# A change to a kernel

A Trainium2 kernel in raw Bass. Each change is traced through the code before it is run; then its result is given, and at the end why.

## The inputs

From the reference program:

~~~python
kernel_name = 'mk_prb_d1_jaxref_r8_855086'
_drawn_inputs = setup_inputs
def setup_inputs(seed: int=0):
    np.random.seed(seed)
    _w = jnp.asarray
    def _L0_attn_setup():
        import jax, jax.numpy as jnp
        import numpy as np
        DIM = 128
        NUM_HEADS = 16
        key = jax.random.key(seed)
        k_x, k_qw, k_qb, k_pw, k_pb = jax.random.split(key, 5)
        x = jax.random.normal(k_x, (2, 256, DIM), dtype=jnp.float32)
        s = 1.0 / np.sqrt(DIM)
        qkv_w = jax.random.uniform(k_qw, (3 * DIM, DIM), minval=-s, maxval=s, dtype=jnp.float32)
        qkv_b = jax.random.uniform(k_qb, (3 * DIM,), minval=-s, maxval=s, dtype=jnp.float32)
        proj_w = jax.random.uniform(k_pw, (DIM, DIM), minval=-s, maxval=s, dtype=jnp.float32)
        proj_b = jax.random.uniform(k_pb, (DIM,), minval=-s, maxval=s, dtype=jnp.float32)
        return {'x': x, 'qkv_w': qkv_w, 'qkv_b': qkv_b, 'proj_w': proj_w, 'proj_b': proj_b}
    _L0_attn_in = _L0_attn_setup()
    def _L0_ffn_setup():
        import jax, jax.numpy as jnp
        import numpy as np
        B, T, D, H, E, TOPK = (2, 256, 128, 512, 8, 2)
        def sq_relu(x):
            return jnp.square(jax.nn.relu(x))
        key = jax.random.key(seed)
        ks = jax.random.split(key, 6)
        s = 0.02
        return {'x': jax.random.normal(ks[0], (B, T, D), dtype=jnp.float32), 'W_router': jax.random.normal(ks[1], (D, E), dtype=jnp.float32) * s, 'W_up': jax.random.normal(ks[2], (E, D, H), dtype=jnp.float32) * s, 'W_down': jax.random.normal(ks[3], (E, H, D), dtype=jnp.float32) * s, 'W_sh_up': jax.random.normal(ks[4], (D, H), dtype=jnp.float32) * s, 'W_sh_down': jax.random.normal(ks[5], (H, D), dtype=jnp.float32) * s}
    _L0_ffn_in = _L0_ffn_setup()
    _d = {'L0_attn_x': _L0_attn_in['x'], 'L0_attn_qkv_w': _L0_attn_in['qkv_w'], 'L0_attn_qkv_b': _L0_attn_in['qkv_b'], 'L0_attn_proj_w': _L0_attn_in['proj_w'], 'L0_attn_proj_b': _L0_attn_in['proj_b'], 'L0_ffn_W_router': _L0_ffn_in['W_router'], 'L0_ffn_W_up': _L0_ffn_in['W_up'], 'L0_ffn_W_down': _L0_ffn_in['W_down'], 'L0_ffn_W_sh_up': _L0_ffn_in['W_sh_up'], 'L0_ffn_W_sh_down': _L0_ffn_in['W_sh_down']}
    _x0 = _d['L0_attn_x']
    _d['L0_attn_x'] = jax.random.normal(jax.random.fold_in(jax.random.key(seed), 1), (16, 256, 128), dtype=_x0.dtype)
    del _x0
    return _d
def setup_inputs(seed=0):
    import zlib
    import numpy as np
    out = dict(_drawn_inputs(seed))
    spreads = {}
    factors = {'L0_ffn_W_router': 3.229, 'L0_ffn_W_up': 3.105, 'L0_ffn_W_down': 2.84}
    for name, (base, spread) in spreads.items():
        noise = np.random.default_rng([zlib.crc32(name.encode()), seed]).standard_normal(out[name].shape)
        drawn = base * np.exp(spread * noise) if base else spread * noise
        out[name] = jnp.asarray(drawn.astype(out[name].dtype))
    for name, factor in factors.items():
        out[name] = (out[name] * factor).astype(out[name].dtype)
    return out
~~~

## The kernel

This version passes the check below. Parts that the changes do not touch are left out, as marked.

~~~python
from contextlib import ExitStack
import concourse.bass as bass
from concourse import mybir
F32 = mybir.dt.float32
F32R = mybir.dt.float32r
I32 = mybir.dt.int32
ALU = mybir.AluOpType
ACT = mybir.ActivationFunctionType
AX_X = mybir.AxisListType.X
P = 128
B, T, D = 16, 256, 128
NH, HD = 16, 8
GROUPS, LANES = 4, 4
TT = T // P
TILES = B * TT
E, H = 8, 512
HC = H // P
FFNS = E + 1
# ... lines 19 to 21 left out
VW = HD + 1
CHUNK = 4
PART = [8, 16, 24]
QLO, KLO = 1, 2
NU = 16
NC = 2
# ... lines 28 to 34 stand in the diff
        def sb(name, shape, dt=F32):
            return ctx.enter_context(nc.sbuf_tensor(name, shape, dt))
        def bank(name):
            return ctx.enter_context(nc.psum_tensor(name, [P, 512], F32))
        def sem(name):
            return ctx.enter_context(nc.semaphore(name))
        X = sb("X", [P, TILES, D])
        xTh = sb("xTh", [P, B * T], F32R)
        xTl = sb("xTl", [P, B * T], F32R)
        Uh = sb("Uh", [P, FFNS, H], F32R)
        Ul = sb("Ul", [P, FFNS, H], F32R)
        Dn = sb("Dn", [P, FFNS, HC, D])
        Wqh = sb("Wqh", [P, 2, GROUPS, P], F32R)
        Wql = sb("Wql", [P, 2, GROUPS, P], F32R)
        wsh = sb("wsh", [P, 3 * D], F32R)
        wsl = sb("wsl", [P, 3 * D], F32R)
        Wp = sb("Wp", [P, D])
        Wr = sb("Wr", [P, E])
        ident = sb("ident", [P, P])
        bias = sb("bias", [P, 20])
        BVP = sb("BVP", [P, 2 * D])
# ... lines 56 to 70 left out
        ys = sb("ys", [P, 2, D])
        G = sb("G", [P, 2, 2 * TT, D])
        xch = sb("xch", [P, 2, T], F32R)
        xcl = sb("xcl", [P, 2, T], F32R)
        xr = sb("xr", [P, 2, TT * D])
        Qd = sb("Qd", [P, GROUPS, T], F32R)
        tmp = sb("tmp", [P, 2, 2, T], F32R)
# ... lines 78 to 80 left out
        PT = sb("PT", [P, 4, 512])
        Mx = sb("Mx", [P, 2, TT, LANES, 2])
        NM = sb("NM", [8, 2, T], F32R)
        OS = sb("OS", [P, 2, 2, T])
        rs = sb("rs", [P, 2, 2 * TT * LANES])
        AN = sb("AN", [P, TT, D])
        AT = sb("AT", [P, T])
        R = sb("R", [P, 2 * T])
        hT = sb("hT", [P, HC, T])
        rows = PT[0:1].rearrange("p a b -> p (a b)")
        ust = OS[:].rearrange("p a b c -> p a (b c)")
        sel = G[:, 0, 0:2, :]
        wst = G[:, 1].rearrange("p a d -> p (a d)")[:, 0:3 * D]
        rr = PT[:, 0:2, :]
        hr = PT[:, 2:4, :].rearrange("p r (c m) -> p r c m", c=HC)
        xs = R[:].rearrange("p (k d) -> p k d", k=4)
        def table(k):
            w = TILES * E
            return Dn[:, LATE:].rearrange("p e c d -> p (e c d)")[:, k * w:k * w + w].rearrange("p (t e) -> p t e", e=E)
# ... lines 100 to 108 stand in the diff
        s_uh = sem("s_uh")
        s_ul = sem("s_ul")
        s_dn = sem("s_dn")
# ... lines 112 to 119 left out
        s_bias = sem("s_bias")
# ... lines 121 to 132 left out
        s_cntr = sem("s_cntr")
        s_tex = sem("s_tex")
        s_pos = sem("s_pos")
        s_scat = [sem("s_scat0"), sem("s_scat1")]
        s_xs = [sem(f"s_xs{c}") for c in range(4)]
        s_xt = sem("s_xt")
# ... lines 139 to 145 left out
        s_ys = sem("s_ys")
# ... lines 147 to 154 left out
        s_s = sem("s_s")
        s_pv = sem("s_pv")
        s_tr = sem("s_tr")
        s_ant = sem("s_ant")
        s_y = sem("s_y")
        s_mt = sem("s_mt")
# ... lines 161 to 166 left out
        s_nm = sem("s_nm")
        s_os = sem("s_os")
        s_at = sem("s_at")
        s_r = sem("s_r")
        s_mx = sem("s_mx")
        s_qk01 = sem("s_qk01")
        s_qk23 = sem("s_qk23")
        s_v = sem("s_v")
        s_rs = sem("s_rs")
        s_nrm = sem("s_nrm")
# ... lines 177 to 179 left out
        s_cmb = sem("s_cmb")
        s_res = sem("s_res")
        s_qb01 = sem("s_qb01")
        s_qb23 = sem("s_qb23")
        s_nmA = sem("s_nmA")
        s_nmB = sem("s_nmB")
        s_out = sem("s_out")
        def wait(eng, s, n):
            if not (isinstance(n, int) and n <= 0):
                eng.wait_ge(s, n)
        def batches(body, eng, after=None, routed=None):
# ... lines 191 to 214 left out
        def finals(b):
            return FINAL.get(b, ()) if isinstance(b, int) else ((b - (ROUTED_AT + 1), 4),)
        block = ctx.enter_context(nc.Block())
        @block.sync
        def _(sp):
# ... lines 220 to 230 left out
            sp.dma_start(Dn[:, 0], w_sdown.rearrange("(c p) d -> p c d", p=P)).then_inc(s_dn0, 16)
            sp.wait_ge(s_qz, 1)
            zero = Qb[:].bitcast(F32).rearrange("p a b c d -> p (a b c d)")[:, 0:NT * D // 2]
            half = NT * P // 2
# ... lines 235 to 237 left out
            sp.wait_ge(s_zero, 32)
            for e in range(LATE - 1):
                sp.dma_start(Dn[:, e + 1], w_down[e].rearrange("(c p) d -> p c d", p=P)).then_inc(s_dn, 16)
            def residual(b, r):
                sp.dma_start(xr[:, r, :].rearrange("p (t d) -> p t d", t=TT),
                             xv[:, bass.ds(b * TT, TT), :]).then_inc(s_xrl[r], 16)
            def spread(n, r, done):
                for q in range(LANES):
                    sp.dma_start(Qb[32 * q:32 * q + 32, r, 2 * n:2 * n + 2, q, :].bitcast(F32),
                                 Qd[32 * q:32 * q + 32, 2 * n:2 * n + 2, :].bitcast(F32)).then_inc(done, 16)
            def maxima(n, r, done):
                for q in range(LANES):
# ... lines 250 to 271 stand in the diff
            def store(c):
                sp.wait_ge(s_fin, c + 1)
                sp.dma_start(ov[:, bass.ds(c * TT, TT), :], X[:, bass.ds(c * TT, TT), :]).then_inc(s_out, 16)
            def routed():
                sp.wait_ge(s_scat[0], 16 * TILES)
                sp.wait_ge(s_scat[1], 16 * TILES)
                sp.wait_ge(s_h, (ROUTED_AT + 2) * NC)
                for j in range(4):
                    sp.dma_start(xs[:, j, :], slots[j * P:j * P + P]).then_inc(s_xs[j], 16)
# ... lines 281 to 292 stand in the diff
                    sp.wait_ge(s_tex, 2)
                    for e in range(LATE - 1, E):
                        sp.dma_start(Dn[:, e + 1], w_down[e].rearrange("(c p) d -> p c d", p=P)).then_inc(s_dn, 16)
            batches(body, sp, after=after, routed=routed)
            store(15)
            sp.wait_ge(s_out, 16 * B)
        @block.gpsimd
        def _(pool):
            nc.gpsimd.memset(ident[:], 0.0).then_inc(s_id, 1)
# ... lines 302 to 322 left out
            def add_bias(b, r):
                pool.wait_ge(s_xrl[r], 16 * (b // 2 + 1))
                x2 = xr[:, r, :].rearrange("p (t d) -> p t d", t=TT)
                nc.gpsimd.tensor_tensor(x2, x2, BVP[:, D:].unsqueeze(1).to_broadcast([P, TT, D]),
                                        ALU.add).then_inc(s_xrb, 1)
            def dispatch(tiles):
                for t in tiles:
# ... lines 330 to 332 left out
                    for k in range(2):
                        pool.indirect_dma_start(
                            out=slots, out_offset=bass.IndirectOffsetOnAxis(ap=pos[:, k, t:t + 1], axis=0),
                            in_=X[:, t, :], in_offset=None).then_inc(s_scat[r], 16)
# ... lines 337 to 347 left out
            pool.wait_ge(s_bias, 1)
            shares = {3: range(4, 8), 4: range(8, 16), 5: range(16, 24), 6: range(24, 32)}
            for b in range(B):
                if b >= 2:
                    pool.wait_ge(s_up, (b - 1) * NC)
                fetch(b, b % 2)
                if b == 3:
                    pool.wait_ge(s_pos, 2)
                    pool.wait_ge(s_zero, 32)
                    dispatch(range(0, 4))
                if b >= 1:
                    add_bias(b - 1, (b - 1) % 2)
                if b in shares:
                    dispatch(shares[b])
                if b == 9:
                    pool.wait_ge(s_yst[0], 8 * NT)
                    pool.wait_ge(s_yst[1], 8 * NT)
                    collect(0)
                    collect(1)
                if b >= 10:
                    collect(b - 8)
            for c in range(8, B):
                collect(c)
                if c == 11:
                    add_bias(B - 1, 1)
        @block.scalar
        def _(act):
            for e in range(FFNS):
                act.wait_ge(s_u[e % 2], 16 * (e // 2 + 1))
                nc.scalar.activation(Uh[:, e, :], ust[:, e % 2, :], ACT.Copy).then_inc(s_uh, 1)
            act.wait_ge(s_stat, 1)
            nc.scalar.activation(nrm[:, 1, :], nrm[:, 0, :], ACT.Sqrt).then_inc(s_sq, 1)
            for c in range(8):
                act.wait_ge(s_xnT, c + 1)
                nc.scalar.activation(xTh[:, 512 * c:512 * c + 512], sbank[c % 2][:], ACT.Copy).then_inc(s_hi, 1)
            act.wait_ge(s_lg, 1)
            nc.scalar.activation(table(0).rearrange("p t e -> p (t e)"), tbank[0][:, 0:TILES * E], ACT.Exp,
                                 scale=-1.0).then_inc(s_sig, 1)
            def ffn(b, k):
                if k in FILL and FILL[k][0] == "up":
# ... lines 388 to 434 stand in the diff
                r = c % 2
                if within(s, 0):
                    act.wait_ge(s_xt, s + 1)
                    wait(act, s_hu, s - 1)
                    nc.scalar.activation(xrh[:, r, :], sbank[0][:, 0:P], ACT.Copy).then_inc(s_xh, 1)
# ... lines 440 to 446 stand in the diff
        def _(dve):
            chain = [0]
            def link(ins):
                chain[0] += 1
                ins.then_inc(s_dve, 1)
                dve.wait_ge(s_dve, chain[0])
# ... lines 453 to 475 left out
            nc.vector.memset(rows[0:1, 1792:1920], 1.0).then_inc(s_rows, 1)
# ... lines 477 to 486 left out
            nc.vector.tensor_scalar(nrm[:, 0, :], mv[:, :, 1], EPS, None, ALU.add).then_inc(s_stat, 1)
            for e in range(FFNS):
                dve.wait_ge(s_uh, e + 1)
                nc.vector.tensor_tensor(Ul[:, e, :], ust[:, e % 2, :], Uh[:, e, :].bitcast(F32), ALU.subtract).then_inc(s_ul, 1)
            dve.wait_ge(s_sq, 1)
            link(nc.vector.reciprocal(nrm[:, 2, :], nrm[:, 1, :]))
            link(nc.vector.tensor_tensor(nrm[:, 3, :], nrm[:, 2, :], nrm[:, 2, :], ALU.mult))
            link(nc.vector.tensor_tensor(nrm[:, 3, :], nrm[:, 3, :], nrm[:, 0, :], ALU.mult))
# ... lines 495 to 505 stand in the diff
                nc.vector.tensor_tensor(xTl[:, cols], sbank[c % 2][:], xTh[:, cols].bitcast(F32),
                                        ALU.subtract).then_inc(s_lo, 1)
# ... lines 508 to 515 left out
            Xf = X[:].rearrange("p t d -> p (t d)")
            def bc(ap):
                return ap.unsqueeze(2).to_broadcast([P, TILES, E])
            def choose():
# ... lines 520 to 537 left out
                nc.vector.tensor_tensor(table(5), table(1), table(2), ALU.add).then_inc(s_M, 1)
                link(nc.vector.tensor_tensor(rm[:, 2, :], rm[:, 0, :], rm[:, 1, :], ALU.add))
                link(nc.vector.tensor_scalar(rm[:, 2, :], rm[:, 2, :], 1e-6, None, ALU.add))
                link(nc.vector.reciprocal(rm[:, 3, :], rm[:, 2, :]))
                for k in range(2):
                    link(nc.vector.tensor_tensor(rm[:, k, :], rm[:, k, :], rm[:, 3, :], ALU.mult))
            def place():
                dve.wait_ge(s_cnt, 1)
# ... lines 546 to 553 stand in the diff
                while step < TILES:
                    nc.vector.tensor_copy(o[:, 0:step], a[:, 0:step])
                    link(nc.vector.tensor_tensor(o[:, step:], a[:, step:], a[:, 0:TILES - step], ALU.add))
                    a, o = o, (tmp_ if o is run else run)
                    step *= 2
                cmp = at.rearrange("p t e -> p (t e)").rearrange("p (e t) -> p e t", e=E)
# ... lines 560 to 585 left out
            def ffn(b, k, q):
                if k not in FILL:
                    return
                kind, n = FILL[k]
                if kind == "up":
                    dve.wait_ge(s_r, b * NC + n + 1)
                    wait(dve, s_dwn, b)
                    nc.vector.tensor_tensor(hT[:, 2 * n:2 * n + 2, :].rearrange("p c m -> p (c m)"), R[:], R[:],
                                            ALU.mult).then_inc(s_h, 1)
                else:
# ... lines 596 to 602 stand in the diff
                    wait(dve, (s_qb01, s_qb23)[n], 64 * b)
# ... lines 604 to 616 stand in the diff
                    AN[:, :, 64 * n:64 * n + 64].rearrange("p q (h d) -> p q h d", d=HD), m[:, :, :, 0:8],
                    rs[:, n, :].rearrange("p (q h) -> p q h", q=TT).unsqueeze(3).to_broadcast([P, TT, 8, HD]),
# ... lines 619 to 660 stand in the diff
                for k in range(2):
                    for t in range(TT):
                        o = Xf[:, bass.ds((c * TT + t) * D, D)]
                        w = rm[:, k, bass.ds(c * TT + t, 1)]
                        ins = nc.vector.scalar_tensor_tensor(out=o, in0=G[:, q, k * TT + t, :], scalar=w, in1=o,
                                                             op0=ALU.mult, op1=ALU.add)
                        if k == 0:
                            ins.then_inc(s_f0, 1)
                    if k == 0:
                        dve.wait_ge(s_f0, (c + 1) * TT)
                ins.then_inc(s_fin, 1)
# ... lines 672 to 676 left out
            def step(s, i, c):
# ... lines 678 to 682 left out
                if within(s, 1):
                    dve.wait_ge(s_hu, s)
                    wait(dve, s_ht, s - 2)
                    nc.vector.tensor_scalar(rr[:, 1 - r, :], tbank[1 - r][:], 0.0, None, ALU.max).then_inc(s_rr, 1)
# ... lines 687 to 693 stand in the diff
        def _(pe):
            pe.wait_ge(s_rows, 1)
            one = rows[0:1, 1792:1793]
# ... lines 697 to 706 stand in the diff
                pe.wait_ge(s_xn, c + 1)
                if c >= 2:
                    pe.wait_ge(s_lo, c - 1)
                for t in range(CHUNK):
                    ins = nc.tensor.transpose(sbank[c % 2][:, t * P:t * P + P], X[:, CHUNK * c + t, :], ident[:])
                ins.then_inc(s_xnT, 1)
            def three(o, lh, ll, rh, rl):
                nc.tensor.matmul(o, lh, rl, start=True, stop=False)
                nc.tensor.matmul(o, ll, rh, start=False, stop=False)
                return nc.tensor.matmul(o, lh, rh, start=False, stop=True)
# ... lines 717 to 726 left out
            pe.wait_ge(s_bias, 1)
# ... lines 728 to 733 left out
            def count():
                pe.wait_ge(s_M, 1)
# ... lines 736 to 742 stand in the diff
                if k not in FILL:
                    return
# ... lines 745 to 781 stand in the diff
                for j in range(SLOTS):
                    if A:
                        if j == 0:
                            pe.wait_ge(s_nmA, 64 * (b + 1))
                        if j == 4:
                            pe.wait_ge(s_nmB, 64 * (b + 1))
                        for u in (2 * j, 2 * j + 1):
                            g, kt, half = u // 4, (u // 2) % 2, u % 2
                            wait(pe, s_e, b * NU + u - 1)
                            nc.tensor.matmul(tbank[u % 2][:], Kd[:, r, g, kt * P:kt * P + P],
# ... lines 792 to 827 stand in the diff
                                pe.wait_ge(s_qb01, 64 * (b + 2))
                            if h == 8:
                                pe.wait_ge(s_qk23, 2 * (b + 1) + 2)
                                pe.wait_ge(s_qb23, 64 * (b + 2))
                            wait(pe, s_mx, (b + 1) * NU + h - 1)
                            for t in range(TT):
                                ins = nc.tensor.matmul(sbank[h % 2][:, t * T:t * T + T],
# ... lines 835 to 886 stand in the diff
                        if j == 0:
                            pe.wait_ge(s_v, b + 1)
                            wait(pe, s_os, 2 * b)
                        if j == 4:
                            pe.wait_ge(s_os, 2 * b + 1)
                        for q in range(LANES):
                            ins = nc.tensor.matmul(obank[32 * q:32 * q + 32, (g % 2) * T:(g % 2) * T + T],
                                                   V[:, r, kt, (4 * g + q) * VW:(4 * g + q) * VW + 32],
# ... lines 895 to 900 stand in the diff
            Dnf = Dn[:].rearrange("p e c d -> p (e c d)")
            def step(s, i, c):
                r = c % 2
                if within(s, 0):
                    pe.wait_ge(s_xs[c % 4], i * 16 + (c // 4 + 1) * 16)
                    wait(pe, s_xl, s)
                    nc.tensor.transpose(sbank[0][:, 0:P], xs[:, c % 4, :], ident[:]).then_inc(s_xt, 1)
                if within(s, 3):
                    j, q = s - 3, 1 - r
                    e = expert(j)
# ... lines 911 to 917 stand in the diff
                    j = s - 2
# ... lines 919 to 925 stand in the diff
                    e = expert(j)
                    pe.wait_ge(s_xl, j + 1)
                    wait(pe, s_rr, j - 1)
                    cols = bass.ds((e + 1) * H, H)
                    three(tbank[q][:], xrh[:, q, :], xrl[:, q, :], Uhf[:, cols], Ulf[:, cols]).then_inc(s_hu, 1)
# ... lines 931 to 937 stand in the diff
                pe.wait_ge(s_ul, FFNS)
                pe.wait_ge(s_dn, 16 * E)
                steps(step, pe)
                pe.wait_ge(s_ys, NT)
            batches(body, pe, after=lambda b: count() if b == 0 else None, routed=routed)
def kernel(L0_attn_x, L0_attn_qkv_w, L0_attn_qkv_b, L0_attn_proj_w, L0_attn_proj_b, L0_ffn_W_router,
# ... lines 944 to 957 left out
    slots = nc.dram_tensor("slots", (NT * P, D), F32, kind="Internal").ap()
# ... lines 959 to 961 left out
~~~

## The check

Each version is built for the chip and then run in the instruction-level simulator with its race detector on. The run must end, and the outputs must be finite and agree with the reference within bounds. A version can fail by a data race, a semaphore race, a deadlock, NaN or inf, wrong values, a read of memory that it has not written, or a refusal by the build. The simulator fills memory that was never written with NaN and refuses most reads of bytes that still belong to an earlier tile. The race detector takes semaphore waits and drains, with what follows from them, as order. Queue order serves between TensorE's matmuls and transposes, except in the row-tile case below; on another engine it does not order a compute instruction's write after an earlier compute instruction's read, whatever the distance. It also counts as data races, when nothing orders them, two engines on one PSUM bank and 32-partition quadrant, reads included; two matmuls from different row tiles of one tiling mode into one bank and quadrant; and two Pool instructions in which different Q7 cores both read or both write the same 16 partitions, the cores being counted from each operand's start partition. A wait on an engine's compute instruction covers its earlier compute instructions. Most reads of SBUF or PSUM bytes last written under another tensor's name are refused, padding included.

## Change 1, to the kernel above

~~~diff
--- before.py
+++ after.py
@@ -28,7 +28,7 @@
 NT = TILES * 2 + E
 LATE = FFNS - 4
 ROUTED_AT = 6
-FILL = {4: ("up", 0), 7: ("up", 1), 14: ("down", 0)}
+FILL = {4: ("up", 0), 8: ("up", 1), 15: ("down", 0)}
 FINAL = {13: ((6, 2), (7, 4), (8, 6)), 14: ((9, 1), (10, 4), (11, 7)), 15: ((12, 3), (13, 6)), 16: ((14, 3),)}
 def build(nc, x, wqkvT, bqkv, wprojT, bproj, w_router, w_up, w_down, w_sup, w_sdown, slots, results, out):
     with ExitStack() as ctx:
@@ -100,9 +100,9 @@
         sbank = [bank("sbank0"), bank("sbank1")]
         tbank = [bank("tbank0"), bank("tbank1")]
         obank = bank("obank")
-        misc = bank("misc")
-        ubank = bank("ubank")
-        ybank = bank("ybank")
+        pbank = bank("pbank")
+        wbank = bank("wbank")
+        fbank = bank("fbank")
         s_x = [sem(f"s_x{c}") for c in range(4)]
         s_w = [sem(f"s_w{c}") for c in range(5)]
         s_u = [sem("s_u0"), sem("s_u1")]
@@ -250,22 +250,21 @@
                     sp.dma_start(Qb[32 * q:32 * q + 1, r, 2 * n:2 * n + 2, q, :].bitcast(F32),
                                  NM[2 * q:2 * q + 2, n, :].bitcast(F32)).then_inc(done, 16)
             def body(b, r, F, A, N, Q, S):
-                if N:
-                    sp.wait_ge(s_qk23, 2 * (b + 1) + 1)
-                    spread(1, 1 - r, s_qb23)
                 if A:
                     sp.wait_ge(s_nm, 2 * b + 2)
                     maxima(1, r, s_nmB)
                 if N:
-                    if F:
-                        sp.wait_ge(s_res, b)
-                    residual(b + 1, 1 - r)
+                    sp.wait_ge(s_qk23, 2 * (b + 1) + 1)
+                    spread(1, 1 - r, s_qb23)
+                    sp.wait_ge(s_nm, 2 * (b + 1) + 1)
+                    maxima(0, 1 - r, s_nmA)
                 if Q:
                     sp.wait_ge(s_qk01, 2 * (b + 2) + 1)
                     spread(0, r, s_qb01)
                 if N:
-                    sp.wait_ge(s_nm, 2 * (b + 1) + 1)
-                    maxima(0, 1 - r, s_nmA)
+                    if F:
+                        sp.wait_ge(s_res, b)
+                    residual(b + 1, 1 - r)
                 if S:
                     for c, _ in finals(b):
                         store(c)
@@ -281,12 +280,18 @@
                 def store_result(j, r):
                     sp.wait_ge(s_ys, j + 1)
                     sp.dma_start(results[bass.ds(j * P, P), :], ys[:, r, :]).then_inc(s_yst[r], 16)
-                with sp.Fori(0, NT // 4 - 1) as i:
+                def load(j, q):
+                    sp.wait_ge(s_xt, j - 3)
+                    sp.dma_start(xs[:, q, :], slots[bass.ds(j * P, P), :]).then_inc(s_xs[q], 16)
+                for j in range(4, 8):
+                    load(j, j % 4)
+                    if j == 7:
+                        store_result(0, 0)
+                with sp.Fori(1, NT // 4 - 1) as i:
                     for q in range(4):
-                        sp.wait_ge(s_xt, i * 4 + q + 1)
-                        sp.dma_start(xs[:, q, :], slots[bass.ds((i * 4 + (q + 4)) * P, P), :]).then_inc(s_xs[q], 16)
-                        store_result(i * 4 + q, q % 2)
-                for j in range(NT - 4, NT):
+                        load(i * 4 + (q + 4), q)
+                        store_result(i * 4 + (q - 3), (q + 1) % 2)
+                for j in range(NT - 7, NT):
                     store_result(j, j % 2)
             def after(b):
                 if b == 0:
@@ -388,47 +393,48 @@
                     n = FILL[k][1]
                     act.wait_ge(s_up, b * NC + n + 1)
                     wait(act, s_h, b * NC + n)
-                    nc.scalar.activation(R[:], ubank[:], ACT.Relu).then_inc(s_r, 1)
+                    nc.scalar.activation(R[:], fbank[:], ACT.Relu).then_inc(s_r, 1)
             def partial(b, r, n, qk, produced, s_t, freed):
                 act.wait_ge(produced, 2 * b + qk + 1)
                 wait(act, freed[0], freed[1])
                 for g in range(2):
-                    ins = nc.scalar.activation(tmp[:, qk, g, :], misc[:, g * T:g * T + T], ACT.Identity,
+                    ins = nc.scalar.activation(tmp[:, qk, g, :], pbank[:, g * T:g * T + T], ACT.Identity,
                                                bias=bias[:, 10 + 4 * qk + 2 * n + g:11 + 4 * qk + 2 * n + g],
                                                scale=bias[:, 8 + qk:9 + qk])
                 ins.then_inc(s_t, 1)
+            def keep_output(b, n):
+                act.wait_ge(s_pv, b * 8 + 4 * n + 4)
+                wait(act, s_tr, 2 * b + n - 1)
+                nc.scalar.activation(OS[:, n], obank[:].rearrange("p (g q) -> p g q", g=2), ACT.Copy).then_inc(s_os, 1)
+            def keep_maxima(b, n, loaded):
+                act.wait_ge(s_mt, 2 * b + n + 1)
+                wait(act, loaded, 64 * b)
+                nc.scalar.activation(NM[:, n, :], wbank[0:8, 0:T], ACT.Copy).then_inc(s_nm, 1)
             def body(b, r, F, A, N, Q, S):
                 for j in range(SLOTS):
-                    if A:
-                        for u in (2 * j, 2 * j + 1):
+                    for u in (2 * j, 2 * j + 1):
+                        if A:
                             act.wait_ge(s_st, b * NU + u + 1)
                             wait(act, s_pv, b * 8 + j - 1)
                             nc.scalar.activation(PT[:, u % 4, :], tbank[u % 2][:], ACT.Exp, scale=SCALE).then_inc(s_e, 1)
+                        if F and u == 0:
+                            keep_output(b - 1, 1)
+                        if A and u == 8:
+                            keep_output(b, 0)
                     if N and j < 2:
                         partial(b + 1, 1 - r, 1, j, s_p23, s_t23, (s_qk01, 2 * (b + 1) + j + 1))
                     if Q and j in (4, 5):
                         partial(b + 2, r, 0, j - 4, s_p01, s_t01, (s_qk23, 2 * (b + 1) + j - 3))
-                    if F and j == 0:
-                        act.wait_ge(s_pv, b * 8)
-                        wait(act, s_tr, 2 * b - 2)
-                        nc.scalar.activation(OS[:, 1], obank[:].rearrange("p (g q) -> p g q", g=2), ACT.Copy).then_inc(s_os, 1)
-                    if A and j == 4:
-                        act.wait_ge(s_pv, b * 8 + 4)
-                        nc.scalar.activation(OS[:, 0], obank[:].rearrange("p (g q) -> p g q", g=2), ACT.Copy).then_inc(s_os, 1)
                     if N:
                         ffn(b + 1, 2 * j)
-                    if A and j == 1:
-                        act.wait_ge(s_mt, 2 * b + 2)
-                        wait(act, s_nmB, 64 * b)
-                        nc.scalar.activation(NM[:, 1, :], misc[0:8, 0:T], ACT.Copy).then_inc(s_nm, 1)
-                    if N and j == 5:
-                        act.wait_ge(s_mt, 2 * (b + 1) + 1)
-                        wait(act, s_nmA, 64 * (b + 1))
-                        nc.scalar.activation(NM[:, 0, :], misc[0:8, 0:T], ACT.Copy).then_inc(s_nm, 1)
-                    if F and j == 2:
+                    if A and j == 0:
+                        keep_maxima(b, 1, s_nmB)
+                    if F and j == 3:
                         act.wait_ge(s_ant, b)
                         wait(act, s_y, b - 1)
-                        nc.scalar.activation(AT[:], misc[:, 0:T], ACT.Copy).then_inc(s_at, 1)
+                        nc.scalar.activation(AT[:], wbank[:, 0:T], ACT.Copy).then_inc(s_at, 1)
+                    if N and j == 4:
+                        keep_maxima(b + 1, 0, s_nmA)
                     if N:
                         ffn(b + 1, 2 * j + 1)
             def step(s, i, c):
@@ -440,7 +446,7 @@
                 if within(s, 2):
                     act.wait_ge(s_ht, s - 1)
                     wait(act, s_yd, s - 3)
-                    nc.scalar.activation(hr[:, r].rearrange("p c m -> p (c m)"), (misc, ubank)[r][:],
+                    nc.scalar.activation(hr[:, r].rearrange("p c m -> p (c m)"), (wbank, fbank)[r][:],
                                          ACT.Square).then_inc(s_hr, 1)
             batches(body, act, routed=lambda: steps(step, act))
         @block.vector
@@ -495,11 +501,11 @@
             link(nc.vector.tensor_scalar(nrm[:, 3, :], nrm[:, 3, :], -0.5, 1.5, ALU.mult, ALU.add))
             link(nc.vector.tensor_tensor(nrm[:, 1, :], nrm[:, 3, :], nrm[:, 2, :], ALU.mult))
             dve.wait_ge(s_bps, 1)
-            link(nc.vector.tensor_copy(bias[:, 0:10], misc[:, 0:10]))
+            link(nc.vector.tensor_copy(bias[:, 0:10], wbank[:, 0:10]))
             for qk in range(2):
                 nc.vector.tensor_scalar(bias[:, 10 + 4 * qk:14 + 4 * qk], bias[:, 4 * qk:4 * qk + 4],
                                         bias[:, 8 + qk:9 + qk], None, ALU.mult)
-            nc.vector.tensor_copy(BVP[:], misc[:, 128:384]).then_inc(s_bias, 1)
+            nc.vector.tensor_copy(BVP[:], wbank[:, 128:384]).then_inc(s_bias, 1)
             def low_part(c):
                 dve.wait_ge(s_hi, c + 1)
                 cols = slice(512 * c, 512 * c + 512)
@@ -546,8 +552,8 @@
                 before, total, run, tmp_, at = table(6), table(7), table(3), table(4), table(0)
                 half = TILES * E
                 nc.vector.memset(cnt[:, 4, :], 0.0)
-                nc.vector.tensor_copy(before.rearrange("p t e -> p (t e)"), ybank[:, 0:half]).then_inc(s_cntr, 1)
-                nc.vector.tensor_copy(total.rearrange("p t e -> p (t e)"), ybank[:, half:2 * half]).then_inc(s_cntr, 1)
+                nc.vector.tensor_copy(before.rearrange("p t e -> p (t e)"), fbank[:, 0:half]).then_inc(s_cntr, 1)
+                nc.vector.tensor_copy(total.rearrange("p t e -> p (t e)"), fbank[:, half:2 * half]).then_inc(s_cntr, 1)
                 dve.wait_ge(s_cntr, 2)
                 a, o = total, run
                 step = 1
@@ -596,7 +602,7 @@
                     dve.wait_ge(s_dwn, b + 1)
                     dve.wait_ge(s_xrb, b + 1)
                     y = xr[:, q, :]
-                    nc.vector.tensor_tensor(y, ybank[:, 0:T], y, ALU.add).then_inc(s_cmb, 1)
+                    nc.vector.tensor_tensor(y, fbank[:, 0:T], y, ALU.add).then_inc(s_cmb, 1)
             def split(b, r, n, qk, s_t, done):
                 dve.wait_ge(s_t, 2 * b + qk + 1)
                 if qk == 0:
@@ -604,13 +610,13 @@
                 for g in range(2):
                     dst = Qd[:, 2 * n + g, :] if qk == 0 else Kd[:, r, 2 * n + g, :]
                     ins = nc.vector.scalar_tensor_tensor(
-                        out=dst, in0=misc[:, g * T:g * T + T], scalar=bias[:, 4 * qk + 2 * n + g:4 * qk + 2 * n + g + 1],
+                        out=dst, in0=pbank[:, g * T:g * T + T], scalar=bias[:, 4 * qk + 2 * n + g:4 * qk + 2 * n + g + 1],
                         in1=tmp[:, qk, g, :].bitcast(F32), op0=ALU.add, op1=ALU.subtract)
                 ins.then_inc(done, 1)
             def normalise(b, n):
                 dve.wait_ge(s_tr, 2 * b + n + 1)
                 wait(dve, s_ant, b)
-                m = misc[:].rearrange("p (q h c) -> p q h c", q=TT, c=32)
+                m = wbank[:].rearrange("p (q h c) -> p q h c", q=TT, c=32)
                 nc.vector.reciprocal(rs[:, n, :].rearrange("p (q h c) -> p q h c", q=TT, c=1), m[:, :, :, 8:9]).then_inc(s_rs, 1)
                 dve.wait_ge(s_rs, 2 * b + n + 1)
                 nc.vector.tensor_tensor(
@@ -619,42 +625,42 @@
                     ALU.mult).then_inc(s_nrm, 1)
             def body(b, r, F, A, N, Q, S):
                 for j in range(SLOTS):
+                    for h in (2 * j, 2 * j + 1):
+                        if N:
+                            dve.wait_ge(s_s, (b + 1) * NU + h + 1)
+                            wait(dve, s_mt, 2 * b + 1 + h // 8)
+                            nc.vector.tensor_reduce(Mx[:, h // 8, :, h % 4, (h // 4) % 2],
+                                                    sbank[h % 2][:].rearrange("p (q k) -> p q k", q=TT), AX_X, ALU.max,
+                                                    negate=True).then_inc(s_mx, 1)
                     if N and j < 2:
                         split(b + 1, 1 - r, 1, j, s_t23, s_qk23)
                     if N and j == 2:
                         dve.wait_ge(s_vps, b + 2)
                         nc.vector.tensor_tensor(
                             V[:, 1 - r, :, 0:NH * VW].rearrange("p t (h c) -> p t h c", c=VW)[:, :, :, 0:HD],
-                            misc[:, 0:2 * D].rearrange("p (t h d) -> p t h d", t=TT, d=HD),
+                            pbank[:, 0:2 * D].rearrange("p (t h d) -> p t h d", t=TT, d=HD),
                             BVP[:, 0:D].rearrange("p (h d) -> p h d", d=HD).unsqueeze(1).to_broadcast([P, TT, NH, HD]),
                             ALU.add).then_inc(s_v, 1)
                     if Q and j in (4, 5):
                         split(b + 2, r, 0, j - 4, s_t01, s_qk01)
-                    for half in range(2):
-                        if N:
-                            h = 2 * j + half
-                            dve.wait_ge(s_s, (b + 1) * NU + h + 1)
-                            wait(dve, s_mt, 2 * (b + 1) - 1 + h // 8)
-                            nc.vector.tensor_reduce(Mx[:, h // 8, :, h % 4, (h // 4) % 2],
-                                                    sbank[h % 2][:].rearrange("p (q k) -> p q k", q=TT), AX_X, ALU.max,
-                                                    negate=True).then_inc(s_mx, 1)
-                        if half == 1:
-                            if S:
-                                for c, at in finals(b):
-                                    if at == j:
-                                        finish(c, c % 2 if isinstance(c, int) else 1 - r)
-                            if F and j == 0:
-                                normalise(b - 1, 1)
-                            if A and j == 4:
-                                normalise(b, 0)
-                            if F and j == 3:
-                                dve.wait_ge(s_y, b)
-                                dve.wait_ge(s_cmb, b)
-                                dve.wait_ge(s_scat[1 - r], (b - 1 - (1 - r)) * 32 + 64)
-                                nc.vector.tensor_tensor(Xf[:, bass.ds((b - 1) * TT * D, TT * D)], misc[:, 0:T],
-                                                        xr[:, 1 - r, :], ALU.add).then_inc(s_res, 1)
-                        if N:
-                            ffn(b + 1, 2 * j + half, 1 - r)
+                    if N:
+                        ffn(b + 1, 2 * j, 1 - r)
+                    if F and j == 1:
+                        normalise(b - 1, 1)
+                    if F and j == 5:
+                        dve.wait_ge(s_y, b)
+                        dve.wait_ge(s_cmb, b)
+                        dve.wait_ge(s_scat[1 - r], (b - 1 - (1 - r)) * 32 + 64)
+                        nc.vector.tensor_tensor(Xf[:, bass.ds((b - 1) * TT * D, TT * D)], wbank[:, 0:T],
+                                                xr[:, 1 - r, :], ALU.add).then_inc(s_res, 1)
+                    if A and j == 6:
+                        normalise(b, 0)
+                    if S:
+                        for c, at in finals(b):
+                            if at == j:
+                                finish(c, c % 2 if isinstance(c, int) else 1 - r)
+                    if N:
+                        ffn(b + 1, 2 * j + 1, 1 - r)
             def finish(c, q):
                 dve.wait_ge(s_res, c + 1)
                 dve.wait_ge(s_G[q], (c // 2 + 1) * 64 if isinstance(c, int) else (c - (0, 1)[q]) * 32 + 64)
@@ -687,7 +693,7 @@
                 if within(s, 3):
                     dve.wait_ge(s_yd, s - 2)
                     wait(dve, s_yst[1 - r], i * 32 + (c - 3) // 2 * 16)
-                    nc.vector.tensor_copy(ys[:, 1 - r, :], (ybank, sbank[1])[1 - r][:, 0:D]).then_inc(s_ys, 1)
+                    nc.vector.tensor_copy(ys[:, 1 - r, :], (pbank, sbank[1])[1 - r][:, 0:D]).then_inc(s_ys, 1)
             batches(body, dve, after=after, routed=lambda: steps(step, dve))
             finish(15, 1)
         @block.tensor
@@ -697,10 +703,10 @@
             for qk in range(2):
                 for g in range(GROUPS):
                     a = 512 + 512 * qk + P * g
-                    nc.tensor.matmul(misc[:, 4 * qk + g:4 * qk + g + 1], rows[0:1, a:a + P], one, start=True, stop=True)
+                    nc.tensor.matmul(wbank[:, 4 * qk + g:4 * qk + g + 1], rows[0:1, a:a + P], one, start=True, stop=True)
                 a = 1536 + P * qk
-                nc.tensor.matmul(misc[:, 8 + qk:9 + qk], rows[0:1, a:a + P], one, start=True, stop=True)
-            nc.tensor.matmul(misc[:, 128:384], rows[0:1, 1792:1920], rows[0:1, 256:512],
+                nc.tensor.matmul(wbank[:, 8 + qk:9 + qk], rows[0:1, a:a + P], one, start=True, stop=True)
+            nc.tensor.matmul(wbank[:, 128:384], rows[0:1, 1792:1920], rows[0:1, 256:512],
                              start=True, stop=True).then_inc(s_bps, 1)
             pe.wait_ge(s_id, 2)
             for c in range(8):
@@ -736,7 +742,7 @@
                 pe.wait_ge(s_sel, 4)
                 pe.wait_ge(s_cmb, 2)
                 for k in range(2):
-                    ins = nc.tensor.matmul(ybank[:, k * TILES * E:(k + 1) * TILES * E], sel[:, k, :],
+                    ins = nc.tensor.matmul(fbank[:, k * TILES * E:(k + 1) * TILES * E], sel[:, k, :],
                                            table(5).rearrange("p t e -> p (t e)"), start=True, stop=True)
                 ins.then_inc(s_cnt, 1)
             def ffn(b, k, q):
@@ -745,37 +751,38 @@
                 kind, n = FILL[k]
                 if kind == "up":
                     wait(pe, s_r, b * NC + n)
+                    if n == 0:
+                        wait(pe, s_cmb, b)
+                        if isinstance(b, int) and b == 2:
+                            pe.wait_ge(s_cntr, 2)
                     for c in range(2):
                         w = slice((2 * n + c) * P, (2 * n + c + 1) * P)
-                        ins = three(ubank[:, c * T:c * T + T], Uh[:, 0, w], Ul[:, 0, w], xch[:, q, :], xcl[:, q, :])
+                        ins = three(fbank[:, c * T:c * T + T], Uh[:, 0, w], Ul[:, 0, w], xch[:, q, :], xcl[:, q, :])
                     ins.then_inc(s_up, 1)
                 else:
                     pe.wait_ge(s_h, b * NC + 2)
-                    wait(pe, s_cmb, b)
-                    if isinstance(b, int) and b == 2:
-                        pe.wait_ge(s_cntr, 2)
                     for t in range(TT):
                         for c in range(HC):
-                            ins = nc.tensor.matmul(ybank[:, t * D:t * D + D], hT[:, c, t * P:t * P + P],
+                            ins = nc.tensor.matmul(fbank[:, t * D:t * D + D], hT[:, c, t * P:t * P + P],
                                                    Dn[:, 0, c, :], start=c == 0, stop=c == HC - 1)
                     ins.then_inc(s_dwn, 1)
             def project(b, r, n, qk, done):
                 wait(pe, s_xc, 2 * (b + 1))
                 for g in range(2):
                     w = 2 * n + g
-                    ins = three(misc[:, g * T:g * T + T], Wqh[:, qk, w, :], Wql[:, qk, w, :], xch[:, r, :], xcl[:, r, :])
+                    ins = three(pbank[:, g * T:g * T + T], Wqh[:, qk, w, :], Wql[:, qk, w, :], xch[:, r, :], xcl[:, r, :])
                 ins.then_inc(done, 1)
             def turn(b, n):
                 pe.wait_ge(s_os, 2 * b + n + 1)
                 for t in range(TT):
                     for g in range(2):
-                        ins = nc.tensor.transpose(misc[:, (2 * t + g) * P:(2 * t + g) * P + P],
+                        ins = nc.tensor.transpose(wbank[:, (2 * t + g) * P:(2 * t + g) * P + P],
                                                   OS[:, n, g, t * P:t * P + P], ident[:])
                 ins.then_inc(s_tr, 1)
             def turn_max(b, n):
                 pe.wait_ge(s_mx, b * NU + 8 * n + 8)
                 for t in range(TT):
-                    ins = nc.tensor.transpose(misc[0:8, t * P:t * P + P],
+                    ins = nc.tensor.transpose(wbank[0:8, t * P:t * P + P],
                                               Mx[:, n, t].rearrange("p q g -> p (q g)"), ident[:])
                 ins.then_inc(s_mt, 1)
             def body(b, r, F, A, N, Q, S):
@@ -792,36 +799,25 @@
                                              Qb[:, r, g, 2 * half:2 * half + 2, :], start=True, stop=True).then_inc(s_st, 1)
                     if N and j == 0:
                         wait(pe, s_qk01, 2 * (b + 1) + 2)
-                        if A:
-                            pe.wait_ge(s_nm, 2 * b + 1)
                         project(b + 1, 1 - r, 1, 0, s_p23)
                     if N and j == 1:
                         pe.wait_ge(s_qk23, 2 * (b + 1) + 1)
-                        if F:
-                            pe.wait_ge(s_nrm, 2 * b)
                         project(b + 1, 1 - r, 1, 1, s_p23)
                     if N and j == 2:
                         pe.wait_ge(s_qk23, 2 * (b + 1) + 2)
-                        if A:
-                            pe.wait_ge(s_nm, 2 * b + 2)
                         for t in range(TT):
-                            ins = three(misc[:, t * D:t * D + D], xch[:, 1 - r, t * P:t * P + P],
+                            ins = three(pbank[:, t * D:t * D + D], xch[:, 1 - r, t * P:t * P + P],
                                         xcl[:, 1 - r, t * P:t * P + P], wsh[:, 2 * D:], wsl[:, 2 * D:])
                         ins.then_inc(s_vps, 1)
                     if Q and j == 4:
                         if N:
                             pe.wait_ge(s_v, b + 2)
-                        if F:
-                            pe.wait_ge(s_res, b)
                         project(b + 2, r, 0, 0, s_p01)
                     if Q and j == 5:
                         pe.wait_ge(s_qk01, 2 * (b + 2) + 1)
-                        if A:
-                            pe.wait_ge(s_nrm, 2 * b + 1)
                         project(b + 2, r, 0, 1, s_p01)
-                    for half in range(2):
+                    for h in (2 * j, 2 * j + 1):
                         if N:
-                            h = 2 * j + half
                             g, q = h // 4, h % 4
                             if h == 0:
                                 pe.wait_ge(s_qk01, 2 * (b + 1) + 2)
@@ -835,52 +831,43 @@
                                                        Qb[:, 1 - r, g, q, t * P:t * P + P], Kd[:, 1 - r, g, :],
                                                        start=True, stop=True)
                             ins.then_inc(s_s, 1)
-                        if half == 1:
-                            if F and j == 0:
-                                if N:
-                                    pe.wait_ge(s_qk23, 2 * (b + 1) + 1)
-                                elif A:
-                                    pe.wait_ge(s_nm, 2 * b + 1)
-                                else:
-                                    pe.wait_ge(s_nrm, 2 * b - 1)
-                                turn(b - 1, 1)
-                            if A and j == 1:
-                                if N:
-                                    pe.wait_ge(s_qk23, 2 * (b + 1) + 2)
-                                if F:
-                                    pe.wait_ge(s_nrm, 2 * b)
-                                turn_max(b, 1)
-                            if F and j == 2:
-                                if N:
-                                    pe.wait_ge(s_v, b + 2)
-                                if A:
-                                    pe.wait_ge(s_nm, 2 * b + 2)
-                                pe.wait_ge(s_nrm, 2 * b)
-                                for t in range(TT):
-                                    ins = nc.tensor.transpose(misc[:, t * P:t * P + P], AN[:, t, :], ident[:])
-                                ins.then_inc(s_ant, 1)
-                            if F and j == 3:
-                                pe.wait_ge(s_at, b)
-                                for t in range(TT):
-                                    ins = nc.tensor.matmul(misc[:, t * D:t * D + D], AT[:, t * P:t * P + P], Wp[:],
-                                                           start=True, stop=True)
-                                ins.then_inc(s_y, 1)
-                            if A and j == 4:
-                                if Q:
-                                    pe.wait_ge(s_qk01, 2 * (b + 2) + 1)
-                                if F:
-                                    pe.wait_ge(s_res, b)
-                                if N:
-                                    pe.wait_ge(s_v, b + 2)
-                                turn(b, 0)
-                            if N and j == 5:
-                                if Q:
-                                    pe.wait_ge(s_qk01, 2 * (b + 2) + 2)
-                                if A:
-                                    pe.wait_ge(s_nrm, 2 * b + 1)
-                                turn_max(b + 1, 0)
+                        if N and h % 2 == 0:
+                            ffn(b + 1, h, 1 - r)
+                    if A and j == 0:
+                        pe.wait_ge(s_nm, 2 * b + 1)
+                        wait(pe, s_nrm, 2 * b - 1)
+                        turn_max(b, 1)
+                    if F and j == 1:
+                        if A:
+                            pe.wait_ge(s_nm, 2 * b + 2)
+                        else:
+                            pe.wait_ge(s_nrm, 2 * b - 1)
+                        turn(b - 1, 1)
+                    if F and j == 3:
+                        pe.wait_ge(s_nrm, 2 * b)
+                        for t in range(TT):
+                            ins = nc.tensor.transpose(wbank[:, t * P:t * P + P], AN[:, t, :], ident[:])
+                        ins.then_inc(s_ant, 1)
+                    if N and j == 4:
+                        if F:
+                            pe.wait_ge(s_at, b)
+                        elif A:
+                            pe.wait_ge(s_nm, 2 * b + 2)
+                        turn_max(b + 1, 0)
+                    if F and j == 5:
+                        pe.wait_ge(s_at, b)
                         if N:
-                            ffn(b + 1, 2 * j + half, 1 - r)
+                            pe.wait_ge(s_nm, 2 * b + 3)
+                        for t in range(TT):
+                            ins = nc.tensor.matmul(wbank[:, t * D:t * D + D], AT[:, t * P:t * P + P], Wp[:],
+                                                   start=True, stop=True)
+                        ins.then_inc(s_y, 1)
+                    if A and j == 6:
+                        if F:
+                            pe.wait_ge(s_res, b)
+                        elif N:
+                            pe.wait_ge(s_nm, 2 * b + 3)
+                        turn(b, 0)
                     if A:
                         g, kt = j // 2, j % 2
                         pe.wait_ge(s_e, b * NU + 2 * j + 2)
@@ -895,6 +882,8 @@
                                                    PT[:, (2 * j + q // 2) % 4, (q % 2) * T:(q % 2) * T + T],
                                                    start=kt == 0, stop=kt == 1)
                         ins.then_inc(s_pv, 1)
+                    if N:
+                        ffn(b + 1, 2 * j + 1, 1 - r)
             def expert(j):
                 return pe.value_load(texi[0:1, bass.ds(j, 1)], min_val=0, max_val=E - 1)
             Uhf, Ulf = (w[:].rearrange("p e h -> p (e h)") for w in (Uh, Ul))
@@ -911,7 +900,7 @@
                     pe.wait_ge(s_hr, j + 1)
                     wait(pe, s_ys, j - 1)
                     for k in range(HC):
-                        ins = nc.tensor.matmul((ybank, sbank[1])[q][:, 0:D], hr[:, q, k, :],
+                        ins = nc.tensor.matmul((pbank, sbank[1])[q][:, 0:D], hr[:, q, k, :],
                                                Dnf[:, bass.ds((e + 1) * H + k * D, D)], start=k == 0, stop=k == HC - 1)
                     ins.then_inc(s_yd, 1)
                 if within(s, 2):
@@ -919,7 +908,7 @@
                     pe.wait_ge(s_rr, j + 1)
                     wait(pe, s_hr, j - 1)
                     for k in range(HC):
-                        ins = nc.tensor.transpose((misc, ubank)[r][:, k * P:k * P + P], rr[:, r, k * P:k * P + P], ident[:])
+                        ins = nc.tensor.transpose((wbank, fbank)[r][:, k * P:k * P + P], rr[:, r, k * P:k * P + P], ident[:])
                     ins.then_inc(s_ht, 1)
                 if within(s, 1):
                     j, q = s - 1, 1 - r
@@ -931,7 +920,8 @@
             def routed():
                 pe.wait_ge(s_mx, (ROUTED_AT + 2) * NU)
                 pe.wait_ge(s_e, (ROUTED_AT + 1) * NU)
-                pe.wait_ge(s_nm, 2 * (ROUTED_AT + 1) + 1)
+                pe.wait_ge(s_qk01, 2 * (ROUTED_AT + 2) + 2)
+                pe.wait_ge(s_nrm, 2 * ROUTED_AT + 1)
                 pe.wait_ge(s_r, (ROUTED_AT + 2) * NC)
                 pe.wait_ge(s_cmb, ROUTED_AT + 2)
                 pe.wait_ge(s_tex, 2)
~~~

### Trace

1. Hunks in order.
   - `FILL` moves up1 from 7 to 8 and down from 14 to 15.
   - Banks `misc`/`ubank`/`ybank` become `pbank` (projections), `wbank` (turns, maxima, AN, y) and `fbank` (up, down, count).
   - SP `body` is reordered. Routed loads from tile 4 on go through `load`, with stores seven tiles behind.
   - ACT gets `keep_output`, `keep_maxima` and new slots.
   - DVE reads the renamed banks. Reductions come first in each slot; normalise(b-1,1) sits at j=1, the residual at j=5, normalise(b,0) at j=6.
   - PE gets new waits in `ffn`, the wbank users reordered with new waits, odd fills after PV, and changed routed banks and entry waits.

2. Are the `pbank` writes ordered after their readers?
   - j=0 waits `s_qk01` 2(b+1)+2, j=1 waits `s_qk23` 2(b+1)+1, and j=2 waits `s_qk23` +2.
   - Q at j=4 waits `s_v` b+2, and j=5 waits `s_qk01` 2(b+2)+1.
   - Each count comes from the DVE instruction that read the previous contents. `split` first waits `s_t`, which follows the ACT reads, so ACT and DVE never meet in the bank. Closed.

3. `wbank`, middle trip b=3. Counts: NM(b,n) gives 2b+n+1, normalise(b,n) gives 2b+n+1, turn(b,n) gives 2b+n+1.
   - j=0 turn_max(3,1) waits `s_nm` 7 and `s_nrm` 5. The last use before it, turn(2,0), is read by normalise(2,0), count 5.
   - j=1 turn(2,1) waits `s_nm` 8, which is NM(3,1).
   - j=3 AN transpose waits `s_nrm` 6, which is normalise(2,1).
   - j=4 turn_max(4,0) waits `s_at` 3.
   - j=5 y waits `s_nm` 9, which is NM(4,0).
   - j=6 turn(3,0) waits `s_res` 3, the residual read of batch 2.
   Every reader is covered.

4. `wbank` at the edges.
   - b=-1: only turn_max(0,0). Earlier contents were the bias columns, read before `s_bias`, and PE waits for `s_bias`.
   - b=0: turn_max(0,1) waits `s_nm` 1, turn_max(1,0) takes the `elif A` wait at 2, and turn(0,0) waits `s_nm` 3.
   - b=15: no N, so y needs only `s_at` 15; turn(15,0) waits `s_res` 15.
   - b=16: turn(15,1) waits `s_nrm` 31, normalise(15,0). Closed.

5. `fbank` now holds up0, up1 and down of a batch c=b+1. up0 waits `s_r` 2c and `s_cmb` c, the DVE read of the previous down. up1 waits `s_r` 2c+1. Down waits `s_h` 2c+2, and DVE's h follows `s_r` 2c+2. `count()` waits `s_cmb` 2. Its readers give `s_cntr` 2, and up0 of batch 2 waits for that. The DVE `after` body is left out, but the old down of batch 2 in the same body already needed that count. Closed.

6. Does moving down to k=15 hang? PE runs PV j=7, then down. DVE reaches k=15 after reductions 14 and 15, waiting `s_dwn` and `s_xrb` c+1. `s_xrb` needs residual(c), which SP issues after `s_res` b, given by DVE at j=5. At b=14, Pool's add_bias(15) follows collect(11); finish(9) is DVE's at j=1, and finish(11) at j=7 needs only that collect. `collect` is left out, but the printed dependences point backwards.

7. DVE now reduces before `split`. At j=0 PE issues project, then h=0 and h=1 (h=1 waits reduction 0). DVE reduces both, then splits after ACT's partial. PE j=1 waits for that split, with nothing of j=1 needed earlier. At j=4 PE puts h=8, then up1, then h=9. up1 waits `s_r` from ACT's k=4 at j=2, and reduction 9 waits behind it without a cycle.

8. ACT.
   - keep_output(b-1,1) after u=0 waits `s_pv` 8b and `s_tr` 2b-2. PE's PV j=0 waits `s_os` 2b.
   - keep_output(b,0) after u=8 waits `s_pv` 8b+4, and PV j=3 is issued before the j=4 scores. PE's u=9 waits only for `s_e` through u=7; PV j=4 waits `s_os` 2b+1.
   - AT at j=3 waits `s_ant` b and `s_y` b-1, so AT is free.
   - NM writes wait for the previous 64 DMA increments. Closed.

9. SP order: maxima(1) of b, spread(1) of b+1, maxima(0) of b+1, spread(0) of b+2, residual. PE at h=8 needs `s_qb23`; SP issues that spread after NM(b,1), which is ready at j=0. Maxima rows overlap rows of the spread. `s_nm` 2(b+1)+1 follows reductions of scores that waited for `s_qb01`, so the write order holds. spread(0) into `Qb[:, r]` groups 0 and 1 waits for `s_qk01` of b+2, after the j=4 projection, so scores j=0..3 of batch b have read them. The earlier waiters of each DMA count pass before the next increments, through `s_qk*` and `s_nm`.

10. DVE write-after-read on `rs` and `AN`. `rs[:, 0]` of b is written after `s_tr` 2b+1, behind PE's wait for `s_nrm` 2b-1, which covers the earlier reader. `rs[:, 1]` is behind the same wait through turn(b-1,1). `AN` is rewritten after `s_ant`. `Mx` is guarded by `s_mt` 2b+1+h//8, equal in value to the old formula.

11. Routed SP loop, NT=72. Static loads 4..7 wait `s_xt` 1..4, then store 0. `Fori(1, 17)` runs i=1..16: loads 8..71 and stores 1..64, parity (q+1)%2 matching 4i+q-3. The tail stores 65..71. The xs slot of tile j is free at `s_xt` j-3. Each ys half is stored 36 times, 576 counts, as Pool expects with 8*NT.

12. Could the later stores hang? The ys copy of tile m needs store m-2, issued after load m+5, which waits for transposes through tile m+1. Tile m+1 needs `s_xl` m+1, made in DVE step m, while the copy is in step m+3. No cycle. Only one store per `s_yst` is in flight, because the next copy waits for it.

13. Routed entry. `pbank` last held project(8,0,1), read by count 18 of `s_qk01`; the wait is 2*8+2=18. `wbank` last held turn(6,0), normalised at `s_nrm` 13. `fbank` is free at `s_cmb` 8, and tbank and sbank by `s_e` and `s_mx`. On exit `s_ys` NT and the `s_hr` waits cover the three banks.

14. Finals: finish(13) at b=15 needs `s_res` 14, made at b=14; finish(14) at b=16 needs 15, made at b=15. Both are earlier.

15. The riskiest access is the chain of six uses of `wbank` by PE, ACT and DVE, above all y at j=5 after turn_max(b+1,0); `pe.wait_ge(s_nm, 2 * b + 3)` closes it. No race or cycle was found, so the forecast is a pass, with residual doubt in the hidden lines.

Verdict before the run: it passes the check (chance of passing: 88 in 100).

### Result

The version deadlocked.

~~~text
DeadlockException: Deadlock detected!
simulate(): machine quiescent with 10 timeline(s) still parked — deadlock:
  Core 0: DVE waits for PL, PL waits for SP, SP waits for DVE.
  The program has branches, so an instruction said to be still to come may never run.
  Core 0: DVE is stuck at I-7803 (FusedRegOps, just before kernel.py:671): s_G0 (Sem155) is 0 and must be >= 64. PL I-854 (DMACopy, kernel.py:347) would add 16, but comes 3 instructions after I-849, where PL is stuck; 31 more instructions would add to it.
  Core 0: PL is stuck at I-849 (TensorTensor, kernel.py:331): s_xr0 (Sem160) is 64 and must be >= 80. SP I-438 (DMACopy, kernel.py:242) would add 16, but comes 1 instruction after I-7761, where SP is stuck; 1 more instruction would add to it.
  Core 0: SP is stuck at I-7761 (FusedRegOps, just before kernel.py:242): s_res (Sem190) is 6 and must be >= 7. DVE I-3613 (TensorTensor, kernel.py:654) would add 1, but comes 21 instructions after I-7803, where DVE is stuck; 5 more instructions would add to it.
  Core 0: PE is stuck at I-6871 (Matmult, kernel.py:830): s_mx (Sem180) is 138 and must be >= 139. DVE I-3446 (TensorReduce, kernel.py:632) adds 1 on each pass of its loop, and DVE is stuck in that loop at I-7803; 63 more instructions would add to it.
  Core 0: ACT is stuck at I-1988 (RegisterAlu, just before
~~~

## Trying a fix

The message, cut in its ACT line, shows DVE waiting for `s_G0` 64, Pool for `s_xr0` 80, and SP for `s_res` 7, now 6. In trip b=7, `finals` puts finish(0) at j=4. Pool runs collect(0) only after add_bias(8), whose 16*(8//2+1)=80 needs residual(8). SP issues that after `s_res` 7, the residual add of batch 6, which the change moved from j=3 to `if F and j == 5`, behind finish(0). Body 13 has the same slip: finish(7) at j=4 needs collect(7), which follows add_bias(14), hence `s_res` 13 from j=5. A repair must put both finishes after that add. Slot 5 does, since `finals` follows it there; moving the add back would break the `wbank` order (y is at j=5).

~~~diff
--- before.py
+++ after.py
@@ -30,5 +30,5 @@
 ROUTED_AT = 6
 FILL = {4: ("up", 0), 8: ("up", 1), 15: ("down", 0)}
-FINAL = {13: ((6, 2), (7, 4), (8, 6)), 14: ((9, 1), (10, 4), (11, 7)), 15: ((12, 3), (13, 6)), 16: ((14, 3),)}
+FINAL = {13: ((6, 2), (7, 5), (8, 6)), 14: ((9, 1), (10, 4), (11, 7)), 15: ((12, 3), (13, 6)), 16: ((14, 3),)}
 def build(nc, x, wqkvT, bqkv, wprojT, bproj, w_router, w_up, w_down, w_sup, w_sdown, slots, results, out):
     with ExitStack() as ctx:
@@ -214,5 +214,5 @@
             return not isinstance(s, int) or lag <= s < NT + lag
         def finals(b):
-            return FINAL.get(b, ()) if isinstance(b, int) else ((b - (ROUTED_AT + 1), 4),)
+            return FINAL.get(b, ()) if isinstance(b, int) else ((b - (ROUTED_AT + 1), 5),)
         block = ctx.enter_context(nc.Block())
         @block.sync
~~~

At j=5 the residual add raises `s_res` before the finish waits, so SP issues the load, Pool adds the bias and collects, and DVE proceeds. SP stores only after that load, and finishes keep their order. In bodies 14 to 16 the collects need only earlier finishes and earlier residual adds. The remaining risk is in the left-out lines of `collect` and in the tail trips, which the deadlock kept from running; a pass is likely. Chance of passing: 88 in 100.

The patched version passed the check.

The run confirms that finish(0) and finish(7) at slot 5 end the deadlock; neither edit was run alone, nor the patched version on a chip. It cures the fault, keeps the change, and delays every looped finish one slot. "A repair must put both finishes after that add" is false: by the printed lines, collect(0) ahead of add_bias(8) and collect(7) ahead of add_bias(14) on Pool would break the cycle too. Moving the add back would not "break the `wbank` order": at j=3, `s_y` would hold DVE before reduction 8, for which PE's score h=10, queued ahead of y, waits.

## Why change 1 failed

An instruction queued behind an unmet wait on its engine does not run, so an increment placed after that wait cannot help to meet it, even through other queues. This follows from each engine taking its queue in order. Before the change the residual add stood at j=3, ahead of both finishes, and that protected the same Pool order.

A chip would hang too, since the semaphores can never reach these counts.

The trace in hindsight. Step 6 went wrong. It asked the right question, residual against `s_xrb` and the finishes, but ran only b=14, where `finish(11) at j=7 needs only that collect`, and closed with "the printed dependences point backwards". Body 7, the first with a finish, was not run, nor was body 13, with `(7, 4)`, though the printed lines point to both; only `batches` and `collect`, whose DMA raises `s_G`, are left out.

Step 14 tested finish(13) and finish(14) against `s_res` only, never against `s_G`.

Step 7 says h=1 waits for reduction 0. The wait is (b+1)*NU+h-1, so h=1 needs no reduction of that batch; h=2 is the first that does. This does not alter the outcome.

To carry over. When an increment moves to a later slot of an engine's loop, list the waits it now falls behind, and follow each through the other queues to see whether any needs that increment. Run this for every body in which such a wait is active, the first included.
